# Final layer-norm stage: output stores moved from the sync queue into the ScalarE loop

A Trainium2 kernel in raw Bass, reviewed for correctness before it was run.

## The reference

~~~python
import numpy as np
import jax
import jax.numpy as jnp
def _softmax(x, axis=-1):
    return jax.nn.softmax(x, axis=axis)
def _gelu(x):
    return jax.nn.gelu(x, approximate=True)
def _silu(x):
    return jax.nn.silu(x)
def _sigmoid(x):
    return jax.nn.sigmoid(x)
def _layernorm(x, axis=-1, eps=1e-05):
    m = jnp.mean(x, axis=axis, keepdims=True)
    v = jnp.var(x, axis=axis, keepdims=True)
    return (x - m) / jnp.sqrt(v + eps)
def _scatter_add(tgt, idx, src, axis=0):
    return tgt.at[idx].add(src)
def _segment_sum(src, seg, n):
    return jax.ops.segment_sum(src, seg, n)
kernel_name = 'mk_seq_postln_d1_jaxref_r4_db6922'
def setup_inputs(seed: int=0):
    np.random.seed(seed)
    _w = jnp.asarray
    def _L0_attn_setup():
        import jax, jax.numpy as jnp
        import numpy as np
        D_MODEL, N_HEADS = (256, 16)
        D_H = D_MODEL // N_HEADS
        D_HR = D_H // 2
        D_LATENT = 64
        THETA = 10000.0
        def rope(x, theta=THETA):
            S, d = (x.shape[-2], x.shape[-1])
            inv = theta ** (-jnp.arange(0, d, 2, dtype=jnp.float32) / d)
            ang = jnp.arange(S, dtype=jnp.float32)[:, None] * inv
            cos, sin = (jnp.cos(ang), jnp.sin(ang))
            x1, x2 = (x[..., 0::2], x[..., 1::2])
            r1 = x1 * cos - x2 * sin
            r2 = x1 * sin + x2 * cos
            return jnp.stack([r1, r2], axis=-1).reshape(x.shape)
        key = jax.random.key(seed)
        ks = jax.random.split(key, 9)
        s = lambda fan_in: 1.0 / np.sqrt(fan_in)
        return {'x': jax.random.normal(ks[0], (4, 512, D_MODEL), jnp.float32), 'W_DQ': jax.random.normal(ks[1], (D_MODEL, D_LATENT), jnp.float32) * s(D_MODEL), 'W_UQ': jax.random.normal(ks[2], (D_LATENT, N_HEADS * D_H), jnp.float32) * s(D_LATENT), 'W_QR': jax.random.normal(ks[3], (D_LATENT, N_HEADS * D_HR), jnp.float32) * s(D_LATENT), 'W_DKV': jax.random.normal(ks[4], (D_MODEL, D_LATENT), jnp.float32) * s(D_MODEL), 'W_UK': jax.random.normal(ks[5], (D_LATENT, N_HEADS * D_H), jnp.float32) * s(D_LATENT), 'W_UV': jax.random.normal(ks[6], (D_LATENT, N_HEADS * D_H), jnp.float32) * s(D_LATENT), 'W_KR': jax.random.normal(ks[7], (D_MODEL, D_HR), jnp.float32) * s(D_MODEL), 'W_O': jax.random.normal(ks[8], (N_HEADS * D_H, D_MODEL), jnp.float32) * s(N_HEADS * D_H)}
    _L0_attn_in = _L0_attn_setup()
    def _L0_ffn_setup():
        import jax, jax.numpy as jnp
        import numpy as np
        NUM_EXPERTS = 8
        TOP_K = 2
        key = jax.random.key(seed)
        ks = jax.random.split(key, 6)
        B, S, D, H, E = (4, 256, 256, 512, NUM_EXPERTS)
        x = jax.random.normal(ks[0], (B, S, D), dtype=jnp.float32)
        Wg = jax.random.normal(ks[1], (D, E), dtype=jnp.float32) * 0.02
        W1 = jax.random.normal(ks[2], (E, D, H), dtype=jnp.float32) * 0.02
        b1 = jax.random.normal(ks[3], (E, H), dtype=jnp.float32) * 0.02
        W2 = jax.random.normal(ks[4], (E, H, D), dtype=jnp.float32) * 0.02
        b2 = jax.random.normal(ks[5], (E, D), dtype=jnp.float32) * 0.02
        return {'x': x, 'Wg': Wg, 'W1': W1, 'b1': b1, 'W2': W2, 'b2': b2}
    _L0_ffn_in = _L0_ffn_setup()
    _d = {'L0_attn_x': _L0_attn_in['x'], 'L0_attn_W_DQ': _L0_attn_in['W_DQ'], 'L0_attn_W_UQ': _L0_attn_in['W_UQ'], 'L0_attn_W_QR': _L0_attn_in['W_QR'], 'L0_attn_W_DKV': _L0_attn_in['W_DKV'], 'L0_attn_W_UK': _L0_attn_in['W_UK'], 'L0_attn_W_UV': _L0_attn_in['W_UV'], 'L0_attn_W_KR': _L0_attn_in['W_KR'], 'L0_attn_W_O': _L0_attn_in['W_O'], 'L0_ffn_Wg': _L0_ffn_in['Wg'], 'L0_ffn_W1': _L0_ffn_in['W1'], 'L0_ffn_b1': _L0_ffn_in['b1'], 'L0_ffn_W2': _L0_ffn_in['W2'], 'L0_ffn_b2': _L0_ffn_in['b2']}
    _x0 = _d['L0_attn_x']
    _d['L0_attn_x'] = jax.random.normal(jax.random.fold_in(jax.random.key(seed), 1), (4, 1024, 256), dtype=_x0.dtype)
    del _x0
    return _d
def reference(L0_attn_x, L0_attn_W_DQ, L0_attn_W_UQ, L0_attn_W_QR, L0_attn_W_DKV, L0_attn_W_UK, L0_attn_W_UV, L0_attn_W_KR, L0_attn_W_O, L0_ffn_Wg, L0_ffn_W1, L0_ffn_b1, L0_ffn_W2, L0_ffn_b2):
    def _L0_attn_ref(x, W_DQ, W_UQ, W_QR, W_DKV, W_UK, W_UV, W_KR, W_O):
        import jax, jax.numpy as jnp
        import numpy as np
        D_MODEL, N_HEADS = (256, 16)
        D_H = D_MODEL // N_HEADS
        D_HR = D_H // 2
        D_LATENT = 64
        THETA = 10000.0
        def rope(x, theta=THETA):
            S, d = (x.shape[-2], x.shape[-1])
            inv = theta ** (-jnp.arange(0, d, 2, dtype=jnp.float32) / d)
            ang = jnp.arange(S, dtype=jnp.float32)[:, None] * inv
            cos, sin = (jnp.cos(ang), jnp.sin(ang))
            x1, x2 = (x[..., 0::2], x[..., 1::2])
            r1 = x1 * cos - x2 * sin
            r2 = x1 * sin + x2 * cos
            return jnp.stack([r1, r2], axis=-1).reshape(x.shape)
        B, S, _ = x.shape
        d_qk = D_H + D_HR
        c_q = x @ W_DQ
        Qc = (c_q @ W_UQ).reshape(B, S, N_HEADS, D_H).transpose(0, 2, 1, 3)
        Qr = (c_q @ W_QR).reshape(B, S, N_HEADS, D_HR).transpose(0, 2, 1, 3)
        Qr = rope(Qr)
        c_kv = x @ W_DKV
        Kc = (c_kv @ W_UK).reshape(B, S, N_HEADS, D_H).transpose(0, 2, 1, 3)
        Kr = rope((x @ W_KR)[:, None, :, :])
        Kr = jnp.broadcast_to(Kr, (B, N_HEADS, S, D_HR))
        V = (c_kv @ W_UV).reshape(B, S, N_HEADS, D_H).transpose(0, 2, 1, 3)
        Q = jnp.concatenate([Qc, Qr], axis=-1)
        K = jnp.concatenate([Kc, Kr], axis=-1)
        scores = jnp.einsum('bhqd,bhkd->bhqk', Q, K)
        scores = jnp.clip(scores, -80.0, 80.0)
        causal = jnp.tril(jnp.ones((S, S), dtype=bool))
        scores = jnp.where(causal, scores, -jnp.inf)
        weights = jax.nn.softmax(scores / jnp.sqrt(jnp.float32(d_qk)), axis=-1)
        attn = jnp.einsum('bhqk,bhkd->bhqd', weights, V)
        attn = attn.transpose(0, 2, 1, 3).reshape(B, S, N_HEADS * D_H)
        return attn @ W_O
    def _L0_ffn_ref(x, Wg, W1, b1, W2, b2):
        import jax, jax.numpy as jnp
        import numpy as np
        NUM_EXPERTS = 8
        TOP_K = 2
        B, S, D = x.shape
        E, _, H = W1.shape
        OUT = W2.shape[2]
        xm = x.reshape(-1, D)
        logits = xm @ Wg
        probs = jax.nn.softmax(logits, axis=-1)
        topk_p, topk_i = jax.lax.top_k(probs, TOP_K)
        flat_e = topk_i.reshape(-1)
        flat_p = topk_p.reshape(-1)
        order = jnp.argsort(flat_e)
        tok_idx = order // TOP_K
        e_sorted = flat_e[order]
        p_sorted = flat_p[order]
        xs = xm[tok_idx]
        y = jnp.zeros((xs.shape[0], OUT), dtype=xs.dtype)
        for e in range(E):
            h = jax.nn.relu(xs @ W1[e] + b1[e])
            ye = h @ W2[e] + b2[e]
            m = (e_sorted == e)[:, None].astype(xs.dtype)
            y = y + m * ye
        y = y * p_sorted[:, None]
        out = jnp.zeros((B * S, OUT), dtype=y.dtype).at[tok_idx].add(y)
        return out.reshape(B, S, OUT)
    x = L0_attn_x
    x = _layernorm(x + _L0_attn_ref(x, L0_attn_W_DQ, L0_attn_W_UQ, L0_attn_W_QR, L0_attn_W_DKV, L0_attn_W_UK, L0_attn_W_UV, L0_attn_W_KR, L0_attn_W_O), axis=-1)
    x = _layernorm(x + _L0_ffn_ref(x, L0_ffn_Wg, L0_ffn_W1, L0_ffn_b1, L0_ffn_W2, L0_ffn_b2), axis=-1)
    return x
_drawn_inputs = setup_inputs
def setup_inputs(seed=0):
    import zlib
    import numpy as np
    out = dict(_drawn_inputs(seed))
    spreads = {}
    factors = {'L0_ffn_b1': 37.544, 'L0_ffn_b2': 8.0}
    for name, (base, spread) in spreads.items():
        noise = np.random.default_rng([zlib.crc32(name.encode()), seed]).standard_normal(out[name].shape)
        drawn = base * np.exp(spread * noise) if base else spread * noise
        out[name] = jnp.asarray(drawn.astype(out[name].dtype))
    for name, factor in factors.items():
        out[name] = (out[name] * factor).astype(out[name].dtype)
    return out
~~~

## The kernel before

This version passed the check below.

Parts that the change does not touch are left out, as marked.

~~~python
from contextlib import ExitStack
import concourse.bass as bass
import numpy as np
from concourse import mybir
ALU = mybir.AluOpType
ACT = mybir.ActivationFunctionType
AX = mybir.AxisListType
F32 = mybir.dt.float32
F32R = mybir.dt.float32r
I32 = mybir.dt.int32
U32 = mybir.dt.uint32
P = 128
B, S, D = 4, 1024, 256
HEADS, DH, DR, LAT = 16, 16, 8, 64
QUAD = 32
GROUPS = HEADS // 4
TILES = S // P
CHUNK = 512
CHUNKS = S // CHUNK
DT = D // P
FIRST_CONSTS = 3
CONSTS = 11
DVE_MAIN_STEPS, DVE_LATE_STEPS = 8, 48
WEIGHT_LOADS = 2 * 8 + 2
STACK_DMAS = 8
E, TOPK, HID = 8, 2, 512
FT = HID // P
EPS = 1e-5
SCALE = float(DH + DR) ** -0.5
CLIP = 80.0
EXP_LO = float(np.exp(-CLIP * SCALE))
EXP_HI = float(np.exp(CLIP * SCALE))
TOKENS = B * S
REGION = TOKENS + P
SPARE = E * REGION
MOE_TILES = (TOKENS * TOPK + E * (P - 1)) // P + 1
assert MOE_TILES % 2 == 0
ROW = D + 2
DUMMY = 2 * P
UNITS = [(g, c, kt, hp) for g in range(GROUPS) for c in range(CHUNKS)
         for kt in range(4 * c + 4) for hp in range(2)]
NU = len(UNITS)
PER_G = NU // GROUPS
C0 = 8
LAG = 6
S_SLOTS, P_SLOTS = 3, LAG + 2
POOL_BEHIND = 1
# ... lines 48 to 56 left out
MASKS_BEFORE = [sum(is_diag(v) for v in range(u)) for u in range(NU + 1)]
N_MASK = MASKS_BEFORE[NU]
MISC = {}
# ... lines 60 to 63 left out
PLAN = dict(proj=[1, 3, 8, 9], ot=[6, 16], at=[10, 12, 17, 20], wo=[11, 14, 19, 22], x1t=[10, 12, 14, 17], lg=[11, 13, 15, 18], x_t=[19, 20, 21, 22], rk=[11], c_t=[14, 18], kr=[19, 20, 21, 22], v=[10, 11, 12, 13])
RSTD_AT, NORM_AT, ROUTE_AT, EXP_AT, GATES_AT, POS_AT, SCATTER_AT = 24, 24, 43, 47, 51, 59, 62
# ... lines 66 to 71 left out
ACT_TAKES = ("x_t", "c_t", "v", "at", "x1t")
LATE = ("at", "wo", "x1t", "lg", "rk")
NEXT = ("x_t", "c_t", "kr", "v")
JOBS = {"proj": 16, "ot": 8, "at": 4, "wo": 4, "x1t": 4, "lg": 4, "rk": 1, "x_t": 4, "c_t": 2,
        "kr": 4, "v": 4}
PROLOGUE = ([("x_t", 0), ("x_t", 1), ("c_t", 0), ("kr", 0), ("proj", 0), ("kr", 1), ("x_t", 2), ("x_t", 3),
             ("proj", 1), ("c_t", 1), ("kr", 2), ("proj", 2), ("kr", 3), ("proj", 3)]
            + [("v", n) for n in range(4)])
EPILOGUE = [("at", 0), ("at", 1), ("wo", 0), ("wo", 1), ("ot", 7), ("at", 2), ("at", 3), ("wo", 2), ("wo", 3),
# ... lines 81 to 104 left out
def layer(nc, x, w_dq, w_uq, w_qr, w_dkv, w_uk, w_uv, w_kr, w_o, wg, w1, b1, w2, b2,
          c_ident, c_sel, c_rope, c_tri, c_iota, out, dbg=None):
    ctx = ExitStack()
    with ctx:
        def sem(name):
            return ctx.enter_context(nc.semaphore(name))
        psum_scope = ExitStack()
        def psum(name, shape, where=None):
            return (where or psum_scope).enter_context(nc.psum_tensor(name, shape, F32))
        x1_d = dbg[0] if dbg else nc.dram_tensor("x1_scratch", (TOKENS, D), F32).ap()
        xs_d = dbg[1] if dbg else nc.dram_tensor("expert_in_scratch", (SPARE + P, ROW), F32).ap()
        ys_d = nc.dram_tensor("expert_out_scratch", (DUMMY + TOPK * TOKENS, D), F32).ap()
        keep = ctx
        def sb(name, shape, dt=F32, where=None):
            return (where or keep).enter_context(nc.sbuf_tensor(name, shape, dt))
        ident = sb("ident", [P, P])
        iota = sb("iota", [P, MOE_TILES + 1])
        lane = iota[:, MOE_TILES:MOE_TILES + 1]
        load = sb("load", [P, TILES + 1, E])
        gate_all = sb("gate_all", [P, B, TOPK, TILES])
        table = sb("table", [P, 2, MOE_TILES], I32)
# ... lines 126 to 170 left out
        A = attn_scope
# ... lines 172 to 198 left out
        NT = MOE_TILES
        EXPERT, READ = range(2)
# ... lines 201 to 236 left out
        with nc.Block() as block:
            @block.sync
            def _(sp):
# ... lines 240 to 265 left out
                def x_in_load(b, m):
                    sp.wait_ge(ready["x_t"], b * 4 + m - 1)
                    sp.nop(nofuse=True)
                    sp.dma_start(x_in[:, m % 2], x_tiles[b * 4 + m]).then_inc(s_xin[m % 2], 16)
                def stack(b, g):
                    sp.wait_ge(s_lo, (b * GROUPS + g + 1) * 4)
                    sp.nop(nofuse=True)
                    if not (isinstance(b, int) and b * GROUPS + g < 2):
                        sp.wait_ge(s_qk, (b * GROUPS + g - 1) * PER_G)
# ... lines 275 to 280 left out
                def body(b, late, nxt):
                    if late:
                        if not (isinstance(b, int) and b < 2):
                            sp.wait_ge(s_x1st, 16 * (b - 1))
                            sp.nop(nofuse=True)
                            sp.wait_ge(s_scat, 256 * (b - 1))
                        sp.nop(nofuse=True)
                        sp.dma_start(z[:, :, 0:D], x_batch[b - 1]).then_inc(s_z, 16)
                    stack(b, 1)
# ... lines 290 to 292 left out
                    if late:
                        sp.wait_ge(s_x1, 8 * b)
                        sp.nop(nofuse=True)
                        sp.dma_start(x1_batch[b - 1], z[:, :, 0:D]).then_inc(s_x1st, 16)
                    stack(b, 2)
# ... lines 298 to 497 left out
            @block.scalar
            def _(act):
                def exp(b, u):
                    _, c, kt, _ = UNITS[u]
                    o = offset_in_chunk(c, kt)
                    act.wait_ge(s_qk, b * NU + u + 1)
                    if not (isinstance(b, int) and b == 0 and u < P_SLOTS):
                        act.wait_ge(s_pv, b * (NU // 2) + (u - P_SLOTS) // 2 + 1)
                    nc.scalar.activation(p_sb[:, u % P_SLOTS, :, o:CHUNK], scores[:, u % S_SLOTS, :, o:CHUNK],
                                         ACT.Exp, scale=SCALE).then_inc(s_exp, 1)
                def evac(kind, n, b, sequence=None):
                    act.wait_ge(ready[kind], b * JOBS[kind] + n + 1)
                    misc = bank_for(kind, n, sequence)
                    m2 = misc.rearrange("p (a n) -> p a n", a=2)
                    if kind == "x_t":
                        if not (isinstance(b, int) and b == 0):
                            act.wait_ge(ready["kr"], b * 4)
                        to = x_t[:, :, n * 2 * P:(n + 1) * 2 * P]
                    elif kind == "c_t":
                        if not (isinstance(b, int) and b == 0):
                            act.wait_ge(ready["proj"], b * 16)
                            act.wait_ge(ready["v"], b * 4)
                        to, m2 = c_t[:, n * CHUNK:(n + 1) * CHUNK], misc
                    elif kind == "v":
                        if not (isinstance(b, int) and b == 0):
                            act.wait_ge(s_vcopy, b)
                            act.wait_ge(s_pv, (b - 1) * (NU // 2) + (GROUPS - 1) * PER_G // 2)
                        last_g = (GROUPS - 1) * 4
                        vh = m2.rearrange("p t (h d) -> p t h d", d=DH)
                        nc.scalar.copy(v_aug[:, 2 * n:2 * n + 2, 0:last_g, 0:DH], vh[:, :, 0:last_g, :])
                        to, m2 = v_new[:, 2 * n:2 * n + 2, :], m2[:, :, last_g * DH:]
                    elif kind == "at":
                        if n >= 2:
                            act.wait_ge(ready["wo"], b * 4 + n - 1)
                        else:
                            act.wait_ge(ready["ot"], b * 8 + 7)
                        to = attn_t[:, n % 2, :, :]
                    elif kind == "x1t":
                        if n >= 2:
                            act.wait_ge(ready["lg"], b * 4 + n - 1)
                        to = x1_t[:, n % 2, :, :]
                    nc.scalar.copy(to, m2).then_inc(taken[kind], 1)
                def acc_out(b, n):
                    units = PER_G * (n // 2) + (C0 if n % 2 == 0 else PER_G)
                    act.wait_ge(s_pv, (b * NU + units) // 2 if isinstance(b, int) else b * (NU // 2) + units // 2)
                    if not (isinstance(b, int) and b == 0 and n < 2):
                        act.wait_ge(ready["ot"], b * 8 + n - 1)
                    nc.scalar.copy(o_t[:, n % 2, :], acc[:]).then_inc(s_acc, 1)
                def router_exp(b, h=None):
                    act.wait_ge(s_dexp, part(b, h))
                    nc.scalar.activation(ex[:, span(h)].rearrange("p t e -> p (t e)"),
                                         dlt[:, span(h)].rearrange("p t e -> p (t e)"), ACT.Exp).then_inc(s_eexp, 1)
# ... lines 550 to 570 left out
                body(0, False, True)
                with act.Fori(1, B - 1) as b:
                    body(b, True, True)
                body(B - 1, True, False)
# ... lines 575 to 582 left out
            def _(dve):
                main, late_t = Tally(), Tally()
                def evac(kind, n, b, sequence=None):
# ... lines 586 to 621 left out
                    elif kind == "wo":
# ... lines 623 to 629 left out
                        dve.wait_ge(c_late, v)
                        dve.nop(nofuse=True)
                        for t in range(2 * n, 2 * n + 2):
                            nc.vector.bn_aggr(mv[:, t, :], stats[:, t, :]).then_inc(s_stat, 1)
# ... lines 634 to 645 left out
                def top_two(b, h=None):
# ... lines 647 to 649 left out
                    if not (isinstance(b, int) and b == 0):
                        dve.wait_ge(s_eexp, b)
                        dve.wait_ge(ready["rk"], b)
                    dve.nop(nofuse=True)
                    for t in tiles:
                        nc.vector.max(top[:, t, :], lg[:, t, :]).then_inc(c_late, 1)
                        v = late_t.next()
                    dve.wait_ge(c_late, v)
                    dve.nop(nofuse=True)
                    for t in tiles:
                        nc.vector.max_index(topi[:, t, :], top[:, t, :], lg[:, t, :]).then_inc(c_late, 1)
# ... lines 661 to 679 left out
                def positions(b, h=None):
                    ts, tiles = span(h), tiles_of(h)
                    dve.wait_ge(taken["rk"], part(b, h))
                    for t in tiles:
                        step(nc.vector.tensor_tensor(load[:, t + 1, :], load[:, t, :], rk[:, 1, t, :], ALU.add))
                    step(nc.vector.tensor_tensor(where_[:, ts], rk[:, 0, ts], load[:, ts, :], ALU.add))
                    step(nc.vector.tensor_tensor(where_[:, ts], where_[:, ts],
                                                 region0[:].unsqueeze(1).to_broadcast([P, len(tiles), E]), ALU.add))
# ... lines 688 to 691 left out
                    if not (isinstance(b, int) and b == 0):
                        dve.wait_ge(s_scat, b * 256)
                    dve.nop(nofuse=True)
                    step(nc.vector.tensor_copy(z[:, ts, D:D + 1], token[:, ts]))
                    step(nc.vector.tensor_copy(z[:, ts, D + 1:D + 2], topf[:, ts, 0:1]))
                    nc.vector.tensor_copy(pos[:, :, ts], posf[:, :, ts]).then_inc(s_posr, 1)
                    if h != 0:
                        step(nc.vector.tensor_copy(load[:, 0, :], load[:, TILES, :]))
                def norm(b, t, h=None):
                    if t == tiles_of(h)[0]:
# ... lines 702 to 749 left out
                def tables():
                    counts = load[:, 0, :]
                    steps = Tally()
                    def step(ins):
# ... lines 754 to 832 left out
            def _(pool):
# ... lines 834 to 840 left out
                def mask(b, u):
                    _, c, kt, _ = UNITS[u]
                    o = offset_in_chunk(c, kt)
                    pool.wait_ge(s_clip, b * NU + u + 1)
                    pool.nop(nofuse=True)
                    pp = p_sb[:, u % P_SLOTS, :, o:o + P]
                    nc.gpsimd.affine_select(out=pp, in_=pp, compare_op=ALU.is_ge, fill=0.0, base=0,
                                            pattern=[[0, 2], [1, P]], channel_multiplier=-1).then_inc(s_mask, 1)
                def rstd_of(b, h=None):
                    ts = span(h)
                    pool.wait_ge(s_stat, part(b, h, TILES))
                    pool.nop(nofuse=True)
                    nc.gpsimd.tensor_scalar(rstd[:, ts], mv[:, ts, 1:2], EPS, None, ALU.add).then_inc(c_pool, 1)
                    pool.wait_ge(c_pool, chain.next())
                    nc.gpsimd.tensor_tensor(rstd[:, ts], rstd[:, ts], expo[:, ts], ALU.pow).then_inc(s_rstd, 1)
                def scatter(b, n, h=None):
                    k, t = n % 2, n // 2
                    if t == tiles_of(h)[0] and k == 0:
                        pool.wait_ge(s_posr, part(b, h))
                        pool.wait_ge(s_x1, part(b, h, TILES))
                        pool.nop(nofuse=True)
                    nc.gpsimd.indirect_dma_start(
                        out=xs_d, out_offset=bass.IndirectOffsetOnAxis(ap=pos[:, k, t:t + 1], axis=0),
# ... lines 864 to 882 left out
                nc.gpsimd.memset(expo[:], -0.5).then_inc(s_pool0, 1)
                nc.gpsimd.memset(load[:], 0.0).then_inc(s_pool0, 1)
                for n in range(4):
                    low_part(0, n)
# ... lines 887 to 895 left out
                    rstd_of(B - 1, h)
                for h in range(2):
                    for n in range(h * TILES, (h + 1) * TILES):
                        scatter(B - 1, n, h)
        psum_scope.close()
        attn_scope.close()
        s_xs = [sem(f"rows_loaded{i}") for i in range(2)]
        s_xsT_ps, s_xsT = sem("rows_t_in_psum"), sem("rows_t_ready")
        s_h_ps, s_h = sem("hidden_in_psum"), sem("hidden_ready")
        s_hT_ps, s_hT = sem("hidden_t_in_psum"), sem("hidden_t_ready")
        s_y_ps, s_y = sem("expert_out_in_psum"), sem("expert_out_ready")
        s_yst = [sem(f"expert_out_stored{i}") for i in range(2)]
        s_dest = sem("destinations_ready")
        c_dest = sem("destination_chain")
        s_res = [sem(f"residual_loaded{i}") for i in range(2)]
        rows = sb("rows", [P, 2, TOPK, TILES, D])
        res = sb("res", [P, 2, TILES, D])
        moe_scope = ExitStack()
        M = moe_scope
        xs = sb("xs", [P, 2, ROW], where=M)
        mine = sb("mine", [P, 2, 1], where=M)
        destf = sb("destf", [P, MOE_TILES], where=M)
        dest = sb("dest", [P, 2, 1], U32, where=M)
        dummy = sb("padding_rows", [P, 2, 1], where=M)
        xs_t = sb("xs_t", [P, 2, DT, P], where=M)
        h = sb("h", [P, 2, HID], where=M)
        h_t = sb("h_t", [P, 2, FT, P], where=M)
        y = sb("y", [P, 2, D], where=M)
        ps_x = [psum(f"ps_x{i}", [P, CHUNK], M) for i in range(2)]
        ps_h = [psum(f"ps_h{i}", [P, CHUNK], M) for i in range(2)]
        ps_t = [psum(f"ps_t{i}", [P, CHUNK], M) for i in range(2)]
        ps_y = [psum(f"ps_y{i}", [P, CHUNK], M) for i in range(2)]
        LOOP_END = MOE_TILES - 2
        with nc.Block() as block:
            @block.sync
            def _(sp):
                def load_rows(n, slot, first=False):
                    row = sp.value_load(table[0:1, READ, bass.ds(n, 1)], min_val=0, max_val=SPARE)
                    if not first:
                        sp.wait_ge(s_xsT_ps, n - 1)
                        sp.wait_ge(c_dest, 2 * n - 2)
                    sp.nop(nofuse=True)
                    sp.dma_start(xs[:, slot, :], xs_d[bass.ds(row, P), :]).then_inc(s_xs[slot], 16)
                load_rows(0, 0, True)
                load_rows(1, 1, True)
                for i in range(2):
                    sp.dma_start(res[:, i], x1_batch[i]).then_inc(s_res[i], 16)
                with sp.Fori(1, MOE_TILES // 2) as pair:
                    load_rows(2 * pair, 0)
                    load_rows(2 * pair + 1, 1)
            @block.tensor
            def _(pe):
                def rows_t(n, slot, first=False):
                    pe.wait_ge(s_xs[slot], 16 * (n // 2 + 1) if isinstance(n, int) else (n - slot) * 8 + 16)
                    if not first:
                        pe.wait_ge(s_xsT, n - 1)
                    for dt in range(DT):
                        mm = nc.tensor.transpose(ps_x[slot][:, dt * P:(dt + 1) * P],
                                                 xs[:, slot, dt * P:(dt + 1) * P], ident[:])
                    mm.then_inc(s_xsT_ps, 1)
                def up(n, slot, first=False):
                    e = pe.value_load(table[0:1, EXPERT, bass.ds(n, 1)], min_val=0, max_val=E - 1)
                    pe.wait_ge(s_xsT, n + 1)
                    if not first:
                        pe.wait_ge(s_h, n - 1)
                    for dt in range(DT):
                        mm = nc.tensor.matmul(ps_h[slot][:, :], xs_t[:, slot, dt, :], w1_sb[:, e, dt, :],
                                              start=dt == 0, stop=dt == DT - 1)
                    mm.then_inc(s_h_ps, 1)
                def hidden_t(n, slot, first=False):
                    pe.wait_ge(s_h, n + 1)
                    if not first:
                        pe.wait_ge(s_hT, n - 1)
                    for f in range(FT):
                        mm = nc.tensor.transpose(ps_t[slot][:, f * P:(f + 1) * P],
                                                 h[:, slot, f * P:(f + 1) * P], ident[:])
                    mm.then_inc(s_hT_ps, 1)
                def down(n, slot, first=False):
                    e = pe.value_load(table[0:1, EXPERT, bass.ds(n, 1)], min_val=0, max_val=E - 1)
                    pe.wait_ge(s_hT, n + 1)
                    if not first:
                        pe.wait_ge(s_y, n - 1)
                    for f in range(FT):
                        mm = nc.tensor.matmul(ps_y[slot][:, 0:D], h_t[:, slot, f, :], w2_sb[:, e, f, :],
                                              start=f == 0, stop=f == FT - 1)
                    mm.then_inc(s_y_ps, 1)
                rows_t(0, 0, True)
                def turn(n, slot):
                    static = isinstance(n, int)
                    if not static or n < MOE_TILES:
                        up(n, slot, static and n < 2)
                    if not static or 1 <= n <= MOE_TILES:
                        hidden_t(n - 1, 1 - slot, static and n < 3)
                    if not static or n + 1 < MOE_TILES:
                        rows_t(n + 1, 1 - slot, static and n < 1)
                    if not static or n >= 2:
                        down(n - 2, slot, static and n < 4)
                for n in range(4):
                    turn(n, n % 2)
                with pe.Fori(2, LOOP_END // 2) as pair:
                    for k in range(2):
                        turn(2 * pair + k, k)
                for n in range(LOOP_END, MOE_TILES + 2):
                    turn(n, n % 2)
            @block.scalar
            def _(act):
                def rows_out(n, slot, first=False):
                    act.wait_ge(s_xsT_ps, n + 1)
                    if not first:
                        act.wait_ge(s_h_ps, n - 1)
                    nc.scalar.copy(xs_t[:, slot].rearrange("p t n -> p (t n)"), ps_x[slot][:, 0:D]).then_inc(s_xsT, 1)
                def relu_out(n, slot, first=False):
                    act.wait_ge(s_hT_ps, n + 1)
                    if not first:
                        act.wait_ge(s_y_ps, n - 1)
                    nc.scalar.activation(h_t[:, slot].rearrange("p t n -> p (t n)"), ps_t[slot][:, :],
                                         ACT.Relu).then_inc(s_hT, 1)
                rows_out(0, 0, True)
                rows_out(1, 1, True)
                relu_out(0, 0, True)
                rows_out(2, 0)
                relu_out(1, 1, True)
                rows_out(3, 1)
                with act.Fori(1, LOOP_END // 2) as pair:
                    for k in range(2):
                        n = 2 * pair
                        relu_out(n + k, k)
                        rows_out(n + k + 2, k)
                for n in range(MOE_TILES - 2, MOE_TILES):
                    relu_out(n, n % 2)
            @block.vector
            def _(dve):
                def hidden(n, slot, first=False):
                    e = dve.value_load(table[0:1, EXPERT, bass.ds(n, 1)], min_val=0, max_val=E - 1)
                    dve.wait_ge(s_h_ps, n + 1)
                    if not first:
                        dve.wait_ge(s_hT_ps, n - 1)
                    static = isinstance(n, int)
                    dve.wait_ge(s_xs[slot], 16 * (n // 2 + 1) if static else (n - slot) * 8 + 16)
                    nc.vector.tensor_tensor(mine[:, slot], xs[:, slot, D + 1:D + 2],
                                            tile_expert[:, bass.ds(n, 1)], ALU.is_equal).then_inc(c_dest, 1)
                    dve.wait_ge(c_dest, 2 * n + 1)
                    nc.vector.scalar_tensor_tensor(destf[:, bass.ds(n, 1)], mine[:, slot], float(-TOKENS),
                                                   xs[:, slot, D:D + 1], ALU.mult, ALU.add).then_inc(c_dest, 1)
                    nc.vector.tensor_tensor(h[:, slot, :], ps_h[slot][:, :], b1_sb[:, e, :], ALU.add).then_inc(s_h, 1)
                def expert_out(n, slot, first=False):
                    e = dve.value_load(table[0:1, EXPERT, bass.ds(n, 1)], min_val=0, max_val=E - 1)
                    dve.wait_ge(s_y_ps, n + 1)
                    if not first:
                        dve.wait_ge(s_yst[slot], (n - slot) * 8)
                    dve.wait_ge(c_dest, 2 * n + 2)
                    nc.vector.tensor_tensor(dest[:, slot], destf[:, bass.ds(n, 1)], dummy[:, slot],
                                            ALU.max).then_inc(s_dest, 1)
                    nc.vector.tensor_tensor(y[:, slot, :], ps_y[slot][:, 0:D], b2_sb[:, e, :], ALU.add).then_inc(s_y, 1)
                for slot in range(2):
                    nc.vector.tensor_scalar(dummy[:, slot], lane, float(slot * P), None, ALU.add)
                hidden(0, 0, True)
                hidden(1, 1, True)
                hidden(2, 0)
                expert_out(0, 0, True)
                hidden(3, 1)
                expert_out(1, 1, True)
                with dve.Fori(2, MOE_TILES // 2) as pair:
                    for k in range(2):
                        n = 2 * pair
                        hidden(n + k, k)
                        expert_out(n + k - 2, k)
                for n in range(MOE_TILES - 2, MOE_TILES):
                    expert_out(n, n % 2)
            @block.gpsimd
            def _(pool):
                def store_rows(n, slot):
                    pool.wait_ge(s_y, n + 1)
                    pool.wait_ge(s_dest, n + 1)
                    pool.nop(nofuse=True)
                    nc.gpsimd.indirect_dma_start(
                        out=ys_d, out_offset=bass.IndirectOffsetOnAxis(ap=dest[:, slot], axis=0),
                        in_=y[:, slot, :], in_offset=None).then_inc(s_yst[slot], 16)
                with pool.Fori(0, MOE_TILES // 2) as pair:
                    store_rows(2 * pair, 0)
                    store_rows(2 * pair + 1, 1)
                for slot in range(2):
                    pool.wait_ge(s_yst[slot], 8 * MOE_TILES)
        moe_scope.close()
        s_rows = [[sem(f"rows_loaded{i}{hf}") for hf in range(2)] for i in range(2)]
        s_gate = sem("batch_gates_ready")
        s_sum = sem("sums_ready")
        s_st = sem("final_stats_ready")
        s_rs = sem("final_rstd_ready")
        s_o = sem("out_ready")
        s_ost = sem("out_stored")
        c_fin, c_fp = sem("final_chain"), sem("final_pool_chain")
        F = ExitStack()
        gate_cur = sb("gate_cur", [P, 2, TOPK, TILES], where=F)
        fst = sb("fst", [P, 2, TILES, 6], where=F)
        fmv = sb("fmv", [P, 2, TILES, 2], where=F)
        frs = sb("frs", [P, 2, TILES, 1], where=F)
        shift = sb("shift", [P, 2, TILES, 1], where=F)
        fexpo = sb("fexpo", [P, TILES, 1], where=F)
        HALF = TILES // 2
        out_batch = out.rearrange("b (t p) d -> b p t d", p=P)
        ys_batch = ys_d[DUMMY:DUMMY + TOPK * TOKENS, :].rearrange("(k b t p) d -> k b p t d", k=TOPK, b=B, p=P)
        def half(hf):
            return slice(hf * HALF, (hf + 1) * HALF)
        with nc.Block() as block:
            @block.sync
            def _(sp):
                def load(b):
                    i = b % 2
                    for hf in range(2):
                        if b >= 2:
                            sp.wait_ge(s_sum, (b - 2) * TILES + (hf + 1) * HALF)
                        for k in range(TOPK):
                            sp.dma_start(rows[:, i, k, half(hf), :], ys_batch[k, b, :, half(hf), :]
                                         ).then_inc(s_rows[i][hf], 16)
                    if b >= 2:
                        sp.wait_ge(s_ost, 32 * (b - 1))
                        sp.dma_start(res[:, i], x1_batch[b]).then_inc(s_res[i], 16)
                def store(b):
                    for hf in range(2):
                        sp.wait_ge(s_o, b * TILES + (hf + 1) * HALF)
                        sp.dma_start(out_batch[b, :, half(hf), :], res[:, b % 2, half(hf), :]).then_inc(s_ost, 16)
                load(0)
                load(1)
                for b in range(B):
                    store(b)
                    if b + 2 < B:
                        load(b + 2)
                sp.wait_ge(s_ost, B * 2 * 16)
            @block.scalar
            def _(act):
                with act.Fori(0, B // 2) as pair:
                    for i in range(2):
                        for hf in range(2):
                            act.wait_ge(s_rs, (2 * pair + i) * 2 + hf + 1)
                            for t in range(hf * HALF, (hf + 1) * HALF):
                                nc.scalar.activation(res[:, i, t, :], res[:, i, t, :], ACT.Identity,
                                                     bias=shift[:, i, t, :], scale=frs[:, i, t, :]).then_inc(s_o, 1)
            @block.gpsimd
            def _(pool):
                nc.gpsimd.memset(fexpo[:], -0.5).then_inc(c_fp, 1)
                pool.wait_ge(c_fp, 1)
                chain = Tally()
                chain.next()
                with pool.Fori(0, B // 2) as pair:
                    chain.enter(pair, 0, 12)
                    for i in range(2):
                        for hf in range(2):
                            ts = half(hf)
                            pool.wait_ge(s_st, (2 * pair + i) * TILES + (hf + 1) * HALF)
                            pool.nop(nofuse=True)
                            nc.gpsimd.tensor_scalar(frs[:, i, ts], fmv[:, i, ts, 1:2], EPS, None, ALU.add
                                                    ).then_inc(c_fp, 1)
                            nc.gpsimd.tensor_scalar(shift[:, i, ts], fmv[:, i, ts, 0:1], -1.0, None, ALU.mult
                                                    ).then_inc(c_fp, 1)
                            chain.next()
                            pool.wait_ge(c_fp, chain.next())
                            pool.nop(nofuse=True)
                            nc.gpsimd.tensor_tensor(frs[:, i, ts], frs[:, i, ts], fexpo[:, ts], ALU.pow
                                                    ).then_inc(c_fp, 1)
                            pool.wait_ge(c_fp, chain.next())
                            pool.nop(nofuse=True)
                            nc.gpsimd.tensor_tensor(shift[:, i, ts], shift[:, i, ts], frs[:, i, ts], ALU.mult
                                                    ).then_inc(s_rs, 1)
                chain.leave(B // 2)
            @block.vector
            def _(dve):
                steps = Tally()
                def sum_half(b, i, hf):
                    tiles = range(hf * HALF, (hf + 1) * HALF)
                    dve.wait_ge(s_rows[i][hf], (b - i) * 16 + 32)
                    for k, signal in enumerate((c_fin, s_sum)):
                        for t in tiles:
                            nc.vector.scalar_tensor_tensor(
                                res[:, i, t, :], rows[:, i, k, t, :], gate_cur[:, i, k, t:t + 1], res[:, i, t, :],
                                ALU.mult, ALU.add).then_inc(signal, 1)
                            if k == 0:
                                v = steps.next()
                        if k == 0:
                            dve.wait_ge(c_fin, v)
                    dve.wait_ge(s_sum, b * TILES + (hf + 1) * HALF)
                    for t in tiles:
                        nc.vector.bn_stats(fst[:, i, t, :], res[:, i, t, :]).then_inc(c_fin, 1)
                        v = steps.next()
                    dve.wait_ge(c_fin, v)
                    dve.nop(nofuse=True)
                    for t in tiles:
                        nc.vector.bn_aggr(fmv[:, i, t, :], fst[:, i, t, :]).then_inc(s_st, 1)
                with dve.Fori(0, B // 2) as pair:
                    steps.enter(pair, 0, 4 * TILES)
                    for i in range(2):
                        b = 2 * pair + i
                        nc.vector.tensor_copy(gate_cur[:, i].rearrange("p k t -> p (k t)"),
                                              gate_all[:, b].rearrange("p k t -> p (k t)")).then_inc(s_gate, 1)
                        dve.wait_ge(s_gate, b + 1)
                        dve.wait_ge(s_res[i], pair * 16 + 16)
                        sum_half(b, i, 0)
                        sum_half(b, i, 1)
                steps.leave(B // 2)
        F.close()
def constants():
    ident = np.eye(P, dtype=np.float32)
    sel = np.zeros((P, P), np.float32)
    for d in range(DR):
        for j in range(4):
            for half in range(2):
                to = QUAD * j + DH + DR * half + d
                sel[DH + d, to] = sel[DH + DR + d, to] = 1.0
    inv = np.float32(10000.0) ** (-np.arange(0, DR, 2, dtype=np.float32) / np.float32(DR))
    ang = np.arange(S, dtype=np.float32)[:, None] * inv.astype(np.float32)
    cos, sin = np.cos(ang).T, np.sin(ang).T
    rope = np.ones((P, S), np.float32)
    for j in range(4):
        for d in range(DR):
            rope[QUAD * j + DH + d] = cos[d // 2]
            rope[QUAD * j + DH + DR + d] = sin[d // 2] if d % 2 else -sin[d // 2]
    tri = np.stack([np.triu(np.ones((P, P), np.float32), 1), np.ones((P, P), np.float32)])
    iota = np.zeros((P, MOE_TILES + 1), np.float32)
    iota[:, 0:MOE_TILES] = np.arange(MOE_TILES)
    iota[:, MOE_TILES] = np.arange(P)
    return {"ident": ident, "sel": sel, "rope": rope, "tri": tri, "iota": iota}
_INS = ["L0_attn_x", "L0_attn_W_DQ", "L0_attn_W_UQ", "L0_attn_W_QR", "L0_attn_W_DKV", "L0_attn_W_UK",
        "L0_attn_W_UV", "L0_attn_W_KR", "L0_attn_W_O", "L0_ffn_Wg", "L0_ffn_W1", "L0_ffn_b1",
        "L0_ffn_W2", "L0_ffn_b2"]
def kernel(**inputs):
    import concourse.bacc as _bacc
    from concourse.bass_utils import run_bass_kernel_spmd as _run
    nc = _bacc.Bacc("TRN2", target_bir_lowering=False, num_devices=1)
    arrays, args = {}, []
    given = {name: np.ascontiguousarray(inputs[name]) for name in _INS} | constants()
    for name, a in given.items():
        arrays[f"in_{name}_dram"] = a
        args.append(nc.dram_tensor(f"in_{name}_dram", a.shape, mybir.dt.from_np(a.dtype), kind="ExternalInput").ap())
    out = nc.dram_tensor("out_0_dram", (B, S, D), F32, kind="ExternalOutput").ap()
    layer(nc, *args, out)
    r = _run(nc, [arrays], core_ids=[0])
    return r.results[0]["out_0_dram"]
~~~

## The change

The last stage normalises each batch in `res` and writes it to the output. The change lets ScalarE issue each half-batch store itself, right after the four activations that produce it, using a view `out_pairs` that the loop register `pair` can index. The sync engine is left with loads only, so the row loads of later batches no longer queue behind the stores. It still waits on `s_ost` before it refills `res` and at the end of the kernel.

~~~diff
--- before.py
+++ after.py
@@ -1092,9 +1092,9 @@
         frs = sb("frs", [P, 2, TILES, 1], where=F)
         shift = sb("shift", [P, 2, TILES, 1], where=F)
         fexpo = sb("fexpo", [P, TILES, 1], where=F)
         HALF = TILES // 2
-        out_batch = out.rearrange("b (t p) d -> b p t d", p=P)
+        out_pairs = out.rearrange("(n i) (t p) d -> i n p t d", i=2, p=P)
         ys_batch = ys_d[DUMMY:DUMMY + TOPK * TOKENS, :].rearrange("(k b t p) d -> k b p t d", k=TOPK, b=B, p=P)
         def half(hf):
             return slice(hf * HALF, (hf + 1) * HALF)
         with nc.Block() as block:
@@ -1110,28 +1110,25 @@
                                          ).then_inc(s_rows[i][hf], 16)
                     if b >= 2:
                         sp.wait_ge(s_ost, 32 * (b - 1))
                         sp.dma_start(res[:, i], x1_batch[b]).then_inc(s_res[i], 16)
-                def store(b):
-                    for hf in range(2):
-                        sp.wait_ge(s_o, b * TILES + (hf + 1) * HALF)
-                        sp.dma_start(out_batch[b, :, half(hf), :], res[:, b % 2, half(hf), :]).then_inc(s_ost, 16)
-                load(0)
-                load(1)
                 for b in range(B):
-                    store(b)
-                    if b + 2 < B:
-                        load(b + 2)
+                    load(b)
                 sp.wait_ge(s_ost, B * 2 * 16)
             @block.scalar
             def _(act):
                 with act.Fori(0, B // 2) as pair:
                     for i in range(2):
+                        b = 2 * pair + i
                         for hf in range(2):
-                            act.wait_ge(s_rs, (2 * pair + i) * 2 + hf + 1)
+                            act.wait_ge(s_rs, b * 2 + hf + 1)
                             for t in range(hf * HALF, (hf + 1) * HALF):
                                 nc.scalar.activation(res[:, i, t, :], res[:, i, t, :], ACT.Identity,
                                                      bias=shift[:, i, t, :], scale=frs[:, i, t, :]).then_inc(s_o, 1)
+                            act.wait_ge(s_o, b * TILES + (hf + 1) * HALF)
+                            act.nop(nofuse=True)
+                            act.dma_start(out_pairs[i, pair, :, half(hf), :], res[:, i, half(hf), :]
+                                          ).then_inc(s_ost, 16)
             @block.gpsimd
             def _(pool):
                 nc.gpsimd.memset(fexpo[:], -0.5).then_inc(c_fp, 1)
                 pool.wait_ge(c_fp, 1)
~~~

## The check

The check is the build for the chip, then a run in the instruction-level simulator with its race detector on. The run must end, and the outputs must be finite and agree with the reference within bounds. The ways it can end:

A. it passes
B. a data race: two accesses to the same memory (SBUF, PSUM or DRAM) that nothing orders, a PSUM bank conflict among them
C. a semaphore race: a wait that different increments can meet, or an increment or clear that is not ordered with a wait and can change what the wait sees
D. deadlock or hang: instructions wait on each other for ever, whether the build finds the cycle, the simulator stops, or the run times out
E. NaN or inf turns up in an output or on the way
F. wrong values: finite, but they differ from the reference by more than the check allows
G. a read of memory that was never written or still holds another tile's data, or an access out of bounds
H. the build refuses the kernel: no space, an operand or instruction that the hardware rules do not allow, or a check of the builder such as low-precision accumulation
I. the chip stops the program with an error

## The review, before the run

**Output indexing: safe.** `out.rearrange("(n i) (t p) d -> i n p t d", i=2, p=P)` maps batch `2*n+i` to `[i, n]`. The store uses `out_pairs[i, pair, :, half(hf), :]`, so each half batch goes to its own place. Source and destination are both [128, 4, 256]. Register-indexed DRAM views on a DMA already occur, as in `x_tiles[b * 4 + m]`.

**Activation before store: safe.** ACT waits `s_o >= b * TILES + (hf + 1) * HALF`, which is 4, 8, 12, … 32. Only ACT increments `s_o`, once per tile, so each wait needs every activation issued so far.

**Row loads: safe.** For b=2 SP waits `s_sum` at 4 and 8, and for b=3 at 12 and 16. DVE raises `s_sum` eight times per batch, in order. `s_rows[i][hf]` keeps one semaphore per slot and half: 32 on the first trip, 64 on the second. The next pair of loads comes only after DVE has passed the earlier wait.

**Deadlock: none found.** Batches 0 and 1 need nothing from `s_ost`. Batch 2 needs `res` slot 0, which needs 32 on `s_ost`; batch 3 needs 64. Eight stores of 16 give 128, which meets the last wait `B * 2 * 16`.

**Reuse of `fmv`, `frs`, `shift`.** Batch 2 overwrites slot 0 only after DVE's wait on `s_res[0]`, so this rests on the `s_ost` wait too.

**`s_ost`: the least trusted place.** SP guards the refill of `res` with `sp.wait_ge(s_ost, 32 * (b - 1))`. For b=2 the wait is 32 and must mean that both halves of batch 0 have left `res[:, 0]`.

Before the change SP issued the stores itself. It ran `store(0)`, then `load(2)` with its wait, then `store(1)`. At the wait for 32 only the two stores of batch 0 existed, so 32 could come only from them. The wait for 64 was equally exact.

Now ACT issues the stores without consulting SP. After batch 0 it continues to i=1 in the same trip. Its waits there are `s_rs` at 3 and 4, then its own `s_o` at 12 and 16. Behind `s_rs` stand Pool on `s_st`, then DVE on `s_rows[1]` and `s_res[1] >= 16`, the latter met by a load from the previous block. None of these depends on `s_ost`, or on SP having passed the wait for 32.

Up to four stores can therefore be in flight on one semaphore when SP waits for 32. The Trainium skill's "DMA: Bandwidth & Descriptors" says that a DMA's 16 is made of separate engine completions, and that two DMAs in flight sharing a semaphore can satisfy a threshold before the earlier one has landed. It also says completion is not FIFO per issuing engine.

With numbers: store(0,0) gives 16, store(0,1) has given 10, and store(1,0) has given 6. The sum is 32, SP passes, and `sp.dma_start(res[:, i], x1_batch[b])` overwrites bytes that store(0,1) is still reading. The wait for 64 has the same hole, since batch 2's stores can be issued before it passes: batch 2 needs only the refill after 32.

Timing would probably hide this. About 24 DVE instructions of sums and statistics separate consecutive stores, so store(0,1) likely lands before store(1,0) starts, and the values would likely be right. A detector that judges by ordering should still report that store(1,0)'s increments are unordered with the wait for 32. That makes a semaphore report likelier than a data race on `res` or wrong values. One store semaphore per `res` slot would repair it: slot 0's next store depends on the refill that follows its wait.

**Numerics and build.** The arithmetic is unchanged, and ACT may issue plain copies as SP does.

Chances: A 0.12, B 0.09, C 0.73, D 0.01, E 0.005, F 0.01, G 0.005, H 0.025, I 0.005.

Forecast: C.

## The result

The version failed with a semaphore race.

~~~text
SemaphoreRace: Activation (I-9057) increments semaphore 185:out_stored from 32 to 48 and is not ordered after SP (I-8981)'s wait for it >= 32, which can be met by Activation (I-9019) (incremented it to 16), Activation (I-9035) (incremented it to 32) and also by Activation (I-9035) (incremented it to 32) and this update: on hardware the wait may pass after either.
~~~

## The repair

A later version passed the same check. Against the failing version:

~~~diff
--- before.py
+++ after.py
@@ -1077,19 +1077,19 @@
                 for slot in range(2):
                     pool.wait_ge(s_yst[slot], 8 * MOE_TILES)
         moe_scope.close()
         s_rows = [[sem(f"rows_loaded{i}{hf}") for hf in range(2)] for i in range(2)]
         s_gate = sem("batch_gates_ready")
         s_sum = sem("sums_ready")
         s_st = sem("final_stats_ready")
         s_rs = sem("final_rstd_ready")
         s_o = sem("out_ready")
-        s_ost = sem("out_stored")
+        s_ost = [sem(f"out_stored{i}") for i in range(2)]
         c_fin, c_fp = sem("final_chain"), sem("final_pool_chain")
         F = ExitStack()
         gate_cur = sb("gate_cur", [P, 2, TOPK, TILES], where=F)
         fst = sb("fst", [P, 2, TILES, 6], where=F)
         fmv = sb("fmv", [P, 2, TILES, 2], where=F)
         frs = sb("frs", [P, 2, TILES, 1], where=F)
         shift = sb("shift", [P, 2, TILES, 1], where=F)
         fexpo = sb("fexpo", [P, TILES, 1], where=F)
         HALF = TILES // 2
@@ -1103,37 +1103,38 @@
                 def load(b):
                     i = b % 2
                     for hf in range(2):
                         if b >= 2:
                             sp.wait_ge(s_sum, (b - 2) * TILES + (hf + 1) * HALF)
                         for k in range(TOPK):
                             sp.dma_start(rows[:, i, k, half(hf), :], ys_batch[k, b, :, half(hf), :]
                                          ).then_inc(s_rows[i][hf], 16)
                     if b >= 2:
-                        sp.wait_ge(s_ost, 32 * (b - 1))
+                        sp.wait_ge(s_ost[i], 32)
                         sp.dma_start(res[:, i], x1_batch[b]).then_inc(s_res[i], 16)
                 for b in range(B):
                     load(b)
-                sp.wait_ge(s_ost, B * 2 * 16)
+                for i in range(2):
+                    sp.wait_ge(s_ost[i], B * 16)
             @block.scalar
             def _(act):
                 with act.Fori(0, B // 2) as pair:
                     for i in range(2):
                         b = 2 * pair + i
                         for hf in range(2):
                             act.wait_ge(s_rs, b * 2 + hf + 1)
                             for t in range(hf * HALF, (hf + 1) * HALF):
                                 nc.scalar.activation(res[:, i, t, :], res[:, i, t, :], ACT.Identity,
                                                      bias=shift[:, i, t, :], scale=frs[:, i, t, :]).then_inc(s_o, 1)
                             act.wait_ge(s_o, b * TILES + (hf + 1) * HALF)
                             act.nop(nofuse=True)
                             act.dma_start(out_pairs[i, pair, :, half(hf), :], res[:, i, half(hf), :]
-                                          ).then_inc(s_ost, 16)
+                                          ).then_inc(s_ost[i], 16)
             @block.gpsimd
             def _(pool):
                 nc.gpsimd.memset(fexpo[:], -0.5).then_inc(c_fp, 1)
                 pool.wait_ge(c_fp, 1)
                 chain = Tally()
                 chain.next()
                 with pool.Fori(0, B // 2) as pair:
                     chain.enter(pair, 0, 12)
                     for i in range(2):
~~~

## Why

**The fault.** All eight output stores raise one semaphore: `act.dma_start(out_pairs[i, pair, :, half(hf), :], res[:, i, half(hf), :]).then_inc(s_ost, 16)`. SP reads that semaphore part-way, before it refills a slot of `res`: `sp.wait_ge(s_ost, 32 * (b - 1))`. For b=2 the value is 32. It is meant to say that both halves of batch 0 have left `res[:, 0]`.

**Counting the message out.** ACT's loop body holds four stores, with i outer and hf inner, and each adds 16. The update to 16 (I-9019) is therefore the store of batch 0, half 0. The update to 32 (I-9035) is batch 0, half 1. The update "from 32 to 48" (I-9057) is the third store, batch 1, half 0. SP's wait for 32 (I-8981) is the one in `load(2)`.

Nothing makes the third store come after that wait. ACT reaches it through its own earlier instructions, `s_rs` at 3 and `s_o` at 12. Behind `s_rs` stand Pool, then DVE, then `s_rows[1]` and the first load of `res[:, 1]`. SP issued those loads in `load(1)` and in the block before, ahead of the wait in `load(2)`.

So 32 can be made of 16 + 16 from the two stores of batch 0. It can also be made of 16 + 16 from batch 0, half 1 and batch 1, half 0, with batch 0, half 0 still in flight. These are the two sets that the message names.

Before the change SP issued the stores itself. It ran `store(0)`, then `load(2)` with the wait, then `store(1)`. The third store did not exist when the wait for 32 ran, so the same count was exact.

**The repair.** `s_ost` becomes a list of two semaphores. The store raises `s_ost[i]`, and the refill waits with `sp.wait_ge(s_ost[i], 32)`. At that wait only the two stores of that slot's first batch can have raised `s_ost[i]`, and 32 is their full sum.

The slot's next store belongs to batch b. ACT reaches it only after Pool and DVE have worked on that batch, and DVE first passes `dve.wait_ge(s_res[i], pair * 16 + 16)` with pair = 1, which is 32. The second 16 of that count comes from the refill, which SP issues after its wait. The next increment is thus ordered behind the wait.

This is a cure, because the wait now proves what the refill needs. It also covers b=3, whose wait for 64 in the failing version was open in the same way to batch 2's stores. The result prints one report, so that second case was not shown.

The final waits `sp.wait_ge(s_ost[i], B * 16)` only follow the split: two trips, two stores, 16 each, 64 per slot. The old final wait of 128 was the exact total of all stores and was not at fault. The `out_pairs` view, the wait on `s_o` and the `nop` are unchanged by the repair.

**Not settled.** The run does not show whether the overlap ever happens in time, whether a data race on `res` would have been reported next, or whether any value would have been wrong.

## On a chip

It could do harm: the Trainium skill's "DMA: Bandwidth & Descriptors" says that a wait on a semaphore shared by two DMAs in flight can pass before the earlier one has landed, and reports this seen on trn2. Here SP would then load `x1_batch[2]` over bytes of `res[:, 0]` that a store may still be reading, and part of batch 0's output could be wrong. How often, if ever, the timing allows it is not shown. ACT runs four activations between one store and the next, while DVE and Pool may run ahead on the next half.

## The review in hindsight

The review forecast C and named the wait, the store and the repair. The deciding step was to ask what ACT must wait for before batch 1's first store, and to find that "None of these depends on `s_ost`, or on SP having passed the wait for 32." Comparing with the old order, where "only the two stores of batch 0 existed" at the wait, showed what the move had removed.

Two details differ from the message and the code. The worked sum 16 + 10 + 6 leaves batch 0, half 1 unfinished. The message's second set instead leaves out batch 0, half 0, with whole increments of 16. Both are the same fault.

The statement "About 24 DVE instructions of sums and statistics separate consecutive stores" is miscounted. `sum_half` issues four instructions in each of two sums, four `bn_stats` and four `bn_aggr`, which is 16, plus one gate copy between batches. That figure served the remark on timing; the forecast of C rests on ordering.

## What to carry to other kernels

When DMAs move from one engine's queue to another's, recheck every wait on their completion semaphore: the old issuer's program order may have been what kept later increments away from an intermediate threshold. For each wait below the semaphore's final total, list every DMA whose increment is not ordered after that wait, and require that only the intended ones can make up the count. Where buffers rotate, consider a completion semaphore for each slot, and check that the slot's next increment comes only after the refill which the wait guards.
